# A change to a kernel

A Trainium2 kernel in raw Bass. Each change is traced through the code before it is run; then its result is given, and at the end why.

## The inputs

From the reference program:

~~~python
kernel_name = 'mk_hybrid_d1_jaxref_r8_f1d7cb'
~~~

The reference program's inputs, by name, type and shape:

~~~text
L0_attn_a_hidden_states: float32 [1, 2048, 256]
L0_attn_a_Wq: float32 [256, 384]
L0_attn_a_Wk: float32 [256, 384]
L0_attn_a_Wv: float32 [256, 384]
L0_attn_a_Wa: float32 [256, 6]
L0_attn_a_Wb: float32 [256, 6]
L0_attn_a_Wg: float32 [256, 384]
L0_attn_a_Wo: float32 [384, 256]
L0_attn_a_conv_q: float32 [384, 4]
L0_attn_a_conv_k: float32 [384, 4]
L0_attn_a_conv_v: float32 [384, 4]
L0_attn_a_rms_w: float32 [64]
L0_attn_b_Wq: float32 [256, 256]
L0_attn_b_Wkv: float32 [256, 64]
L0_attn_b_Wk: float32 [64, 256]
L0_attn_b_Wv: float32 [64, 256]
L0_attn_b_Wo: float32 [256, 256]
L0_ffn_gate_up_proj: float32 [8, 352, 256]
L0_ffn_down_proj: float32 [8, 256, 176]
L0_ffn_router_w: float32 [8, 256]
~~~

## The kernel

This version passes the check below. Parts that the changes do not touch are left out, as marked.

~~~python
from contextlib import ExitStack
import numpy as np
import concourse.bass as bass
from concourse import mybir
P = 128
F32 = mybir.dt.float32
F32R = mybir.dt.float32r
BF16 = mybir.dt.bfloat16
I32 = mybir.dt.int32
U32 = mybir.dt.uint32
ALU = mybir.AluOpType
ACT = mybir.ActivationFunctionType
AX = mybir.AxisListType
T, D = 2048, 256
KD = D // P
CH = 512
NCH = T // CH
TPC = CH // P
PAD = 4
EPS = 1e-5
HA, HV, TAPS = 6, 64, 4
# ... lines 22 to 25 left out
SLOT_TILES = 23
HB, HD = 16, 16
LAT = 64
PERSIST = 16
WIN = PERSIST + 2 * P
HG = HB // 2
STK = 3 * HD
# ... lines 33 to 35 left out
def now(it, k=1, n=1):
    return (it + 1) * n + k
def before(it, k=1, n=1):
    return it * n + k
def build(nc, t, out):
    ctx = ExitStack()
    with ctx:
        def sb(name, shape, dt=F32):
            return ctx.enter_context(nc.sbuf_tensor(name, shape, dt))
        def sem(name):
            return ctx.enter_context(nc.semaphore(name))
# ... lines 47 to 51 left out
        xTh = sb("xTh", [P, KD, PAD + T], F32R)
        xTl = sb("xTl", [P, KD, PAD + T], F32R)
        xn = sb("xn", [P, T // P, D])
        stats = sb("stats", [P, TPC, 6])
        meanvar = sb("meanvar", [P, TPC, 2])
        rstd = sb("rstd", [P, TPC])
        vareps = sb("vareps", [P, TPC])
        minus_half = sb("minus_half", [P, 32])
        ident = sb("ident_sb", [P, P])
        bank = [ctx.enter_context(nc.psum_tensor(f"bank{i}", [P, 2, CH], F32)) for i in range(4)]
# ... lines 62 to 65 left out
        def xcols(it, t0=0, n=TPC):
            return x[:, bass.ds(it * (TPC * D) + t0 * D, n * D)]
        class Tail:
            def __init__(self, ph, base=0):
                self.turn0 = 0
                self.base = base
                self.y_ready = early_sem(f"y_ready{ph}")
                self.x_new = early_sem(f"x_new{ph}")
                self.stat_ready = early_sem(f"stat{ph}")
                self.mv_ready = early_sem(f"mv{ph}")
                self.vareps_ready = early_sem(f"vareps{ph}")
                self.rstd_ready = early_sem(f"rstd{ph}")
                self.xn_ready = early_sem(f"xn{ph}")
                self.xT_ready = early_sem(f"xT{ph}")
                self.xh_ready = early_sem(f"xh{ph}")
                self.xl_ready = early_sem(f"xl{ph}")
# ... lines 82 to 112 left out
        def tail_pe(pe, tl, it):
            pe.wait_ge(tl.xn_ready, now(it + tl.turn0, TPC, TPC))
            for k in range(KD):
                for i in range(TPC):
                    last = pe.transpose(psY[:, k, i * P:(i + 1) * P], xn[:, it * TPC + i, k * P:(k + 1) * P], ident[:])
# ... lines 118 to 178 left out
        recurrence(nc, ctx, rec_ctx, rec_wts, x, xn, xTh, xTl, yT, psY, bank, tl, credit, tail_stats_dve, tail_xn_dve, tail_split_dve,
                   tail_pool, tail_pe, tail_act, early_sem, ident, minus_half, m)
        nc.clear_and_free_semaphores(early_sems)
        nc.all_engine_barrier()
        ffn_sems = {}
# ... lines 184 to 191 stand in the diff
def recurrence_weights(nc, ctx, prep, t, sem):
    def sb(name, shape, dt=F32):
        return ctx.enter_context(nc.sbuf_tensor(name, shape, dt))
# ... lines 195 to 197 left out
    woh, wol = sb("woh", [P, GT, D], F32R), sb("wol", [P, GT, D], F32R)
# ... lines 199 to 205 left out
    def pb(name, shape, dt=F32):
        return prep.enter_context(nc.sbuf_tensor(name, shape, dt))
# ... lines 208 to 229 left out
    def load(sp):
        for dst, src in loads:
            sp.dma_start(dst, src).then_inc(a_in, 16)
# ... lines 233 to 245 left out
        for h, l, raw in ((wvh, wvl, wv_raw), (wabh, wabl, wab_raw)):
# ... lines 247 to 265 left out
        for h, l, raw in ((wgh, wgl, wg_raw), (woh, wol, wo_raw)):
# ... lines 267 to 270 left out
def recurrence(nc, octx, ctx, wts, x, xn, xTh, xTl, yT, psY, bank, tl, credit, tail_stats_dve, tail_xn_dve, tail_split_dve,
               tail_pool, tail_pe, tail_act, osem, ident, minus_half, m):
    wfh, wfl, wvh, wvl, wgh, wgl, woh, wol, wabh, wabl, sel, selr, headsum, convv, rmsw, sscale = wts
    with ctx:
        def sb(name, shape, dt=F32):
            return ctx.enter_context(nc.sbuf_tensor(name, shape, dt))
        sem = osem
# ... lines 278 to 328 left out
        with nc.Block() as block:
            @block.tensor
            def _(pe):
                credit(pe, (vg_ready, NVG), (f_ready, 1), (ab_ready, 1), (beta_ready, 1), (alpha_ready, 1),
                       (ss_ready, 1), (rT_ready, 1), (rb_ready, 1), (tl.y_ready, 1), (tl.xT_ready, 1))
                def angles(it, u):
# ... lines 335 to 337 left out
                    for j in range(TAPS):
                        for k in range(KD):
                            cols = bass.ds(it * CH + PAD - TAPS + 1 + j, CH)
                            for wt, xx in ((wfh, xTh), (wfl, xTh), (wfh, xTl)):
                                last = pe.matmul(psV[:, u], wt[:, k, j, u * P:(u + 1) * P], xx[:, k, cols],
# ... lines 343 to 346 left out
                def project(it, dst, wh, wl, c0, c1):
                    n = 0
                    for k in range(KD):
                        cols = bass.ds(it * CH + PAD, CH)
                        for wt, xx in ((wh, xTh), (wl, xTh), (wh, xTl)):
                            last = pe.matmul(dst, wt[:, k, c0:c1], xx[:, k, cols],
# ... lines 353 to 369 left out
                def betas(it):
# ... lines 371 to 374 left out
                    for u in range(UNITS):
                        pe.matmul(psB[:, u], sel[:, 2 + u], sgh[:], start=True, stop=False)
                        last = pe.matmul(psB[:, u], sel[:, 2 + u], sgl[:], start=False, stop=True)
                    last.then_inc(beta_ready, 1)
                def alphas(it):
                    pe.wait_ge(o2_ready, before(it, GT, GT))
                    for u in range(UNITS):
                        pe.matmul(psF[:, u], sel[:, u], sgh[:], start=True, stop=False)
                        last = pe.matmul(psF[:, u], sel[:, u], sgl[:], start=False, stop=True)
                    last.then_inc(alpha_ready, 1)
                def squares(it):
                    for g in range(GT):
                        pe.wait_ge(sq_ready, now(it, g + 1, GT))
                        for i in range(TPC):
                            last = pe.matmul(psB[:, 0, i * HA:(i + 1) * HA], sq[:, g, i * P:(i + 1) * P],
# ... lines 390 to 392 left out
                def rms_transposed(it, ahead):
# ... lines 394 to 396 left out
                    for i in range(TPC):
                        last = pe.transpose(psB[0:HA, 1, i * P:(i + 1) * P], rms[:, i * HA:(i + 1) * HA], ident[:])
                    last.then_inc(rT_ready, 1)
                def rms_spread(it):
                    pe.wait_ge(rl_ready, now(it))
                    for u in range(UNITS):
                        pe.matmul(psF[:, u], selr[0:HA, u], rmsh[:], start=True, stop=False)
                        last = pe.matmul(psF[:, u], selr[0:HA, u], rmsl[:], start=False, stop=True)
                    last.then_inc(rb_ready, 1)
                def project_out(it):
                    pe.wait_ge(ol_ready, now(it))
                    pe.wait_ge(tl.xl_ready, before(it + tl.turn0))
                    for i in range(TPC):
                        n = 0
                        for g in range(GT):
                            for oo, ww in ((oh, woh), (ol, woh), (oh, wol)):
                                last = pe.matmul(yT[:, i * D:(i + 1) * D], oo[:, g, i * P:(i + 1) * P], ww[:, g],
# ... lines 414 to 506 left out
            def _(dve):
# ... lines 508 to 525 left out
                def taps(it, j):
                    for i in range(VT):
                        src = vraw[:, i, PAD - TAPS + 1 + j:PAD - TAPS + 1 + j + CH]
# ... lines 529 to 619 left out
class Routed:
    def __init__(self, nc, octx, t, sem):
        def sb(name, shape, dt=F32):
            return octx.enter_context(nc.sbuf_tensor("f_" + name, shape, dt))
# ... lines 624 to 635 left out
        self.both = sb("both", [P, NE, TH], BF16)
# ... lines 637 to 651 left out
        self.small_in, self.w_in = sem("f_small_in"), sem("f_w_in")
# ... lines 653 to 656 left out
        self.y_out = [sem(f"f_y_out{i}") for i in range(YB)]
        self.got = [sem(f"f_got{i}") for i in range(GB)]
        self.mix_done, self.x_new = sem("f_mix"), sem("f_xnew")
        self.st_done, self.mv_done, self.ve_done, self.rstd_done = sem("f_st"), sem("f_mv"), sem("f_ve"), sem("f_rstd")
        self.xn_done, self.xT_done, self.xh_done, self.xl_done = sem("f_xn"), sem("f_xT"), sem("f_xh"), sem("f_xl")
    def load(self, sp, t):
        sp.dma_start(self.r_raw[:], t["wr"].rearrange("(k p) m -> p k m", p=P)).then_inc(self.small_in, 16)
        sp.dma_start(self.t_raw[:], t["tri"]).then_inc(self.small_in, 16)
        sp.dma_start(self.lower[:], t["lower"].broadcast_to([P, NE * NE])).then_inc(self.small_in, 16)
        sp.dma_start(self.tile_index[:], t["tile"]).then_inc(self.small_in, 16)
        for k in range(KD):
            sp.dma_start(self.gu[:, k], t["wgu"][k * P:(k + 1) * P]).then_inc(self.w_in, 16)
        sp.wait_ge(self.prep, 1)
        for h in range(2):
            sp.dma_start(self.xs[h].rearrange("(t p) d -> p t d", p=P),
                         self.zero[:].unsqueeze(1).broadcast_to([P, SLOT_TILES, D])).then_inc(self.filled, 16)
# ... lines 673 to 676 left out
    def prepare(self, dve):
        dve.wait_ge(self.small_in, 64)
        dve.tensor_copy(self.wr[:, :, 0], self.r_raw[:]).then_inc(self.prep, 1)
        dve.tensor_copy(self.tri[:], self.t_raw[:])
# ... lines 681 to 687 stand in the diff
NTH = T // P // 2
NU = 2 * NTH
NG = 2 * SLOT_TILES
TAKEN, RANKED, COPIED, EXPERTS_KNOWN, SLOTS_KNOWN, DIFF_KNOWN, SHARED = 2, 10, 12, 19, 29, 32, 35
def routed(turn, h, n):
    return (2 * turn + h) * SHARED + n
def tile_no(turn, j):
    return turn * NG + j
def unit_no(turn, c):
# ... lines 697 to 705 stand in the diff
            mm = pe.matmul(dst[:, i * 2 * NE:i * 2 * NE + NE], xTl[:, k, cols], m.wr[:, k, 0],
                           start=False, stop=True, skip_group_check=True)
    mm.then_inc(m.lg_ready, 1)
def pe_ranks(pe, m, turn, h, dst):
    pe.wait_ge(m.route, routed(turn, h, RANKED))
    chosen = m.both[:].rearrange("p e i -> p (e i)")
    pe.matmul(dst[:, 0:NE * NTH], m.tri[:], chosen, start=True, stop=True)
    pe.matmul(dst[:, NE * NTH:2 * NE * NTH], m.ones[:], chosen, start=True, stop=True).then_inc(m.pre_ready, 1)
class Routing:
    def __init__(self, dve, m, turn, h):
        self.dve, self.m, self.turn, self.h, self.n = dve, m, turn, h, 0
# ... lines 717 to 720 left out
    def take(self, src):
# ... lines 722 to 754 left out
    def experts(self):
        dve, m = self.dve, self.m
        self.step(dve.tensor_reduce(m.cnt[:], m.tot[:].rearrange("p (e i) -> p e i", e=NE), AX.X, ALU.add))
        self.step(dve.tensor_scalar(m.tiles_e[:], m.cnt[:], P / 2 - 0.5, 1.0 / P, ALU.add, ALU.mult))
        self.step(dve.tensor_scalar(m.tiles_e[:], m.tiles_e[:], MAGIC, -MAGIC, ALU.add, ALU.add))
        self.step(dve.tensor_tensor_scan(m.ends[:], m.ones8[:, 0:NE], m.tiles_e[:], 0.0, ALU.mult, ALU.add))
        self.step(dve.tensor_tensor(m.past[:], m.tile_index[:].unsqueeze(2).broadcast_to([1, SLOT_TILES, NE]),
                                    m.ends[0:1].unsqueeze(1).broadcast_to([1, SLOT_TILES, NE]), ALU.is_ge))
        self.step(dve.tensor_reduce(m.eidf[:], m.past[:], AX.X, ALU.add))
        self.step(dve.tensor_scalar(m.eid[:, self.h], m.eidf[:], NE - 1.0, 2.0 * FH, ALU.min, ALU.mult))
        assert self.n == EXPERTS_KNOWN
# ... lines 766 to 804 left out
def pool_gather(pool, m, back, turn, c):
    h, i, n = c // NTH, c % NTH, unit_no(turn, c)
    if i == 0:
        for r in range(YB):
            pool.wait_ge(m.y_out[r], 16 * uses(tile_no(turn, (h + 1) * SLOT_TILES), r, YB))
    if n >= GB:
        pool.wait_ge(m.x_new, n - GB + 1)
    for e in range(2):
        pool.indirect_dma_start(back[:, n % GB, e], None, m.ys[h],
                                bass.IndirectOffsetOnAxis(m.slots[:, h, e, i:i + 1], 0)).then_inc(m.got[n % GB], 16)
def pool_deviation(pool, m, vareps, meanvar, rstd, minus_half, c):
    pool.wait_ge(m.mv_done, c + 1)
    pool.tensor_scalar(vareps[:, 0:1], meanvar[:, 0, 1:2], EPS, None, ALU.add).then_inc(m.ve_done, 1)
    pool.wait_ge(m.ve_done, c + 1)
    pool.wait_ge(m.xn_done, c)
    pool.tensor_tensor(rstd[:, 0:1], vareps[:, 0:1], minus_half[:, 0:1], ALU.pow).then_inc(m.rstd_done, 1)
def dve_mix(dve, m, back, xblk, turn, c):
    n = unit_no(turn, c)
    dve.wait_ge(m.got[n % GB], 32 * (n // GB + 1))
    dve.scalar_tensor_tensor(xblk(c), back[:, n % GB, 0], m.share[:, 0, c:c + 1], xblk(c), ALU.mult, ALU.add)\
       .then_inc(m.mix_done, 1)
    dve.wait_ge(m.mix_done, n + 1)
    dve.scalar_tensor_tensor(xblk(c), back[:, n % GB, 1], m.share[:, 1, c:c + 1], xblk(c), ALU.mult, ALU.add)\
       .then_inc(m.x_new, 1)
def dve_unit_stats(dve, m, stats, meanvar, xblk, c):
    dve.wait_ge(m.x_new, c + 1)
    dve.bn_stats(stats[:, 0, :], xblk(c)).then_inc(m.st_done, 1)
    dve.wait_ge(m.st_done, c + 1)
    if c > 0:
        dve.wait_ge(m.rstd_done, c)
    dve.bn_aggr(meanvar[:, 0, :], stats[:, 0, :]).then_inc(m.mv_done, 1)
def dve_unit_norm(dve, m, xn, meanvar, rstd, xblk, c):
    dve.wait_ge(m.rstd_done, c + 1)
    dve.tensor_scalar(xn[:, c], xblk(c), meanvar[:, 0, 0:1], rstd[:, 0:1], ALU.subtract, ALU.mult).then_inc(m.xn_done, 1)
def pe_unit_transposed(pe, m, xn, ident, psZ, c, users=1):
    pe.wait_ge(m.xn_done, c + 1)
    if c >= users:
        pe.wait_ge(m.xl_done, c - users + 1)
    for k in range(KD):
        mm = pe.transpose(psZ[:, k * P:(k + 1) * P], xn[:, c, k * P:(k + 1) * P], ident[:])
    mm.then_inc(m.xT_done, 1)
def act_unit_high(act, m, xTh, psZ, c):
    act.wait_ge(m.xT_done, c + 1)
    act.activation(xTh[:, :, c * P:(c + 1) * P], psZ[:, 0:D].rearrange("p (k c) -> p k c", k=KD), ACT.Copy).then_inc(m.xh_done, 1)
def dve_unit_low(dve, m, xTh, xTl, psZ, c):
    dve.wait_ge(m.xh_done, c + 1)
    dve.tensor_tensor(xTl[:, :, c * P:(c + 1) * P], psZ[:, 0:D].rearrange("p (k c) -> p k c", k=KD),
                      xTh[:, :, c * P:(c + 1) * P].bitcast(F32), ALU.subtract).then_inc(m.xl_done, 1)
def experts(nc, m, back, x, xn, xTh, xTl, stats, meanvar, vareps, rstd, minus_half, bank, osem, sems, ident, last,
            at=None, out=None, stored=None):
# ... lines 855 to 859 left out
    ctx = ExitStack()
    def sem(name):
        if name not in sems:
            sems[name] = osem("f_" + name)
        return sems[name]
    with ctx:
        def sb(name, shape, dt=F32):
            return ctx.enter_context(nc.sbuf_tensor(f"f{turn + 1}_{name}", shape, dt))
# ... lines 868 to 875 left out
            at.raw_in(sb("raw", [P, 1152]))
# ... lines 877 to 886 left out
        def xblk(c):
# ... lines 888 to 895 left out
        with nc.Block() as block:
            @block.sync
            def _(sp):
                def load(j):
                    g = tiles(j)
                    sp.wait_ge(m.sent[j // NT], 256 * (turn + 1))
                    if g >= XB:
                        sp.wait_ge(tx_done, g - XB + 1)
                    sp.dma_start(xin[:, g % XB], m.xs[j // NT][j % NT * P:(j % NT + 1) * P]).then_inc(x_in[g % XB], 16)
# ... lines 905 to 1138 left out
def expert_inputs(a):
    gup = np.asarray(a["L0_ffn_gate_up_proj"])
    lower = (np.arange(NE)[None, :] < np.arange(NE)[:, None]).astype(np.float32).reshape(1, -1)
    return {
        "wgu": gup.transpose(2, 0, 1).reshape(D, NE * 2 * FH),
        "wd": np.concatenate([np.asarray(a["L0_ffn_down_proj"]).transpose(2, 0, 1),
                              np.zeros((FH, NE, 2 * FH - D), np.float32)], 2).reshape(FH, NE * 2 * FH),
        "wr": np.asarray(a["L0_ffn_router_w"]).T,
        "lower": lower,
# ... lines 1148 to 1154 stand in the diff
    SLOTS = HB // 2
    NQUAD = SLOTS // 2
    HV1 = HD + 1
    CG = 32
    SCALE = HD ** -0.5
    LEAD = 2
    ctx = ExitStack()
# ... lines 1162 to 1180 stand in the diff
        VP = sb("VP", [P, NQUAD, 4 * CG])
        OT = sb("OT", [P, NQUAD * P])
        prob = sb("prob", [P, 2, 2, 2 * 2 * P])
        pp = sb("pp", [P, 2 * P])
        m = sb("m", [P, 2, SLOTS])
        mp = sb("mp", [P, 2, SLOTS])
        nm = sb("nm", [P, 2, HB])
        nmT = sb("nmT", [HB, 2, P], F32R)
# ... lines 1189 to 1211 stand in the diff
        k_ready, kh_done, kl_done = sem("b_k"), sem("b_kh"), sem("b_kl")
        v_ready, v_done = sem("b_v"), sem("b_vdone")
        q_in, k_in = [sem("b_q_in0"), sem("b_q_in1")], [sem("b_k_in0"), sem("b_k_in1")]
# ... lines 1215 to 1225 left out
        xn_done, xT_ready, xh_done, xl_done = sem("b_xn"), sem("b_xT"), sem("b_xh"), sem("b_xl")
        def quad(n, u):
            return NQUAD * n + u
        def halves(n):
            return 96 * (n // 2 + 1)
        def ring(n):
            return slice((n % RING) * P, (n % RING + 1) * P)
        def ring2(hc):
            return slice((2 * hc % RING) * P, (2 * hc % RING + 2) * P)
        def xblk(b):
            return x[:, b * D:(b + 1) * D]
        NSTEP = NQUAD + 1
        PERIODS = NB + 4
        PROJ = {}
        for hc in range(1, NHC):
            PROJ[2 * hc - 2, 0] = ("lat", hc)
# ... lines 1242 to 1255 stand in the diff
                        sp.wait_ge(q_pads, 2)
                    if hc >= 3:
                        sp.wait_ge(t_ready, quad(2 * hc - 5, NQUAD))
                    for half in range(2):
                        for blk, src in enumerate((qh, ql, qh)):
                            rows = slice(64 * half + HD * blk, 64 * half + HD * blk + HD)
                            sp.dma_start(QS[rows, :, ring2(hc)].bitcast(F32),
                                         src[64 * half:64 * half + 64].bitcast(F32)).then_inc(q_in[hc % 2], 16)
                def stack_k(hc):
                    sp.wait_ge(kl_done, hc + 1)
                    if hc == 0:
                        sp.wait_ge(k_pads, 2)
                    if hc >= 3:
                        sp.wait_ge(t_ready, quad(2 * hc - 4, NQUAD))
                    for half in range(2):
                        for blk, src in enumerate((kh, kh, kl)):
                            rows = slice(64 * half + HD * blk, 64 * half + HD * blk + HD)
                            sp.dma_start(KS[rows, :, ring2(hc)].bitcast(F32),
                                         src[64 * half:64 * half + 64].bitcast(F32)).then_inc(k_in[hc % 2], 16)
                def max_rows(n):
                    sp.wait_ge(nmt_done, n + 1)
                    for half in range(2):
                        row = 64 * half + 3 * HD
                        sp.dma_start(QS[row:row + 1, :, ring(n)].bitcast(F32),
                                     nmT[half * SLOTS:(half + 1) * SLOTS, n % 2].bitcast(F32)).then_inc(nm_in[n % 2], 16)
# ... lines 1281 to 1284 left out
                for i in range(HB // 2):
                    c = i % 4 * CG
                    sp.dma_start(VP[i * PERSIST:(i + 1) * PERSIST, i // 4:NQUAD:2, c:c + HV1],
                                 V[0:PERSIST, 0].rearrange("p (g i) d -> p g i d", g=2)[:, :, i]).then_inc(vp_in, 16)
                for n in range(PERIODS):
                    if 0 <= n - 1 < NB:
                        max_rows(n - 1)
                    hc = n // 2 + 1
                    if hc < NHC and n % 2 == 0:
                        stack_q(hc)
# ... lines 1295 to 1305 stand in the diff
                                     KS[r:r + STK, :, 0:PERSIST]).then_inc(kp_done, 1)
                    for i in range(NQUAD):
                        c = (2 * i + half) * PERSIST
# ... lines 1309 to 1316 stand in the diff
                    pool.tensor_tensor(rstd[:, 0:1], vareps[:, 0:1], minus_half[:, 0:1], ALU.pow).then_inc(rstd_done, 1)
                def keep(b, u):
                    pool.wait_ge(e_done, quad(b, u + 1))
                    halves_of = prob[:, quad(b, u) % 2].rearrange("p h (i w k) -> p (h i) w k", i=2, w=2)
# ... lines 1321 to 1325 left out
                for n in range(PERIODS):
                    b = n - LEAD
                    for u in range(NSTEP):
                        if 0 <= b < NB and u >= 1:
# ... lines 1330 to 1335 stand in the diff
                    n = 0
                    for k in range(KD):
                        for w, xx in ((wh, xTh), (wl, xTh), (wh, xTl)):
                            mm = pe.matmul(dst, w[name][:, k, c0:c1], xx[:, k, hc * 2 * P:(hc + 1) * 2 * P],
# ... lines 1340 to 1342 left out
                def task(what, hc):
                    if what == "lat":
                        if hc == 0:
                            pe.wait_ge(wl_done, 1)
                        else:
# ... lines 1348 to 1353 stand in the diff
                            pe.wait_ge(wl_done, 2)
                        pe.wait_ge(latl_done, hc + 1)
                        if hc >= 2:
                            pe.wait_ge(nmt_done, 2 * hc - 2)
                        for g in range(KD):
                            mm = project(psJ[:, g * 2 * P:(g + 1) * 2 * P], "bq", g * P, (g + 1) * P, hc)
                        mm.then_inc(q_ready, 1)
                    elif what == "k":
                        if hc == 0:
                            pe.wait_ge(wl_done, 3)
                        pe.wait_ge(ql_done, hc + 1)
                        if 2 * hc - 2 >= 4:
                            pe.wait_ge(xl_done, 2 * hc - 5)
                        for g in range(KD):
                            for n, (w, z) in enumerate(((wh, lath), (wl, lath), (wh, latl))):
                                mm = pe.matmul(psJ[:, g * 2 * P:(g + 1) * 2 * P], w["bk"][:, g * P:(g + 1) * P], z[:],
                                               start=n == 0, stop=n == 2)
                        mm.then_inc(k_ready, 1)
                    else:
                        if hc == 0:
                            pe.wait_ge(wl_done, 4)
# ... lines 1375 to 1382 left out
                def scores(n, u):
# ... lines 1384 to 1396 left out
                    for i in range(2):
                        for half in range(2):
                            rows = slice(64 * half, 64 * half + STK)
# ... lines 1400 to 1423 left out
                def transposed(b, u):
# ... lines 1425 to 1431 left out
                    for i in range(2):
                        for w in range(2):
                            if b == 0 and w == 0:
                                continue
                            for half in range(2):
                                rows = slice(64 * half, 64 * half + 64)
# ... lines 1438 to 1452 left out
                def values_persist(b):
                    if b == 0:
                        pe.wait_ge(pp_zero, 1)
                        pe.wait_ge(vp_in, 16 * HB // 2)
# ... lines 1457 to 1464 left out
                def values(b, u):
# ... lines 1466 to 1468 left out
                    for w in range(2):
                        if b == 0 and w == 0:
                            continue
                        for i in range(2):
                            for half in range(2):
                                j = 2 * i + half
                                c = (2 * i + w) * P
                                mm = pe.matmul(psO[CG * j:CG * j + HV1, u * P:(u + 1) * P], V[:, (b - 1 + w) % RING, 4 * u + j],
                                               prob[:, quad(b, u) % 2, half, c:c + P],
                                               start=False, stop=True, skip_group_check=True)
# ... lines 1479 to 1485 stand in the diff
                    mm.then_inc(o_ready, 1)
                def max_transposed(n):
                    pe.wait_ge(nm_done, n + 1)
                    if n % 2 == 1 and n // 2 + 2 <= NHC - 1:
                        pe.wait_ge(latl_done, n // 2 + 3)
                    elif n % 2 == 0 and n // 2 + 1 <= NHC - 1:
                        pe.wait_ge(kl_done, n // 2 + 2)
                    elif n >= 4:
                        pe.wait_ge(xl_done, n - 3)
                    pe.transpose(psJ[0:HB, 0:P], nm[:, n % 2], ident[:]).then_inc(mt_ready, 1)
                def out_transposed(b):
# ... lines 1497 to 1499 left out
                    for k in range(KD):
                        mm = pe.transpose(psY[:, k * P:(k + 1) * P], on[:, k * P:(k + 1) * P], ident[:])
                    mm.then_inc(oT_ready, 1)
                def project_out(b):
                    pe.wait_ge(ol_done, b + 1)
                    if b == 0:
                        pe.wait_ge(wl_done, 5)
# ... lines 1507 to 1525 left out
                for n in range(PERIODS):
                    b = n - LEAD
                    for u in range(NSTEP):
# ... lines 1529 to 1542 left out
                        if u == 0 and 0 <= b - 1 < NB:
                            values(b - 1, NQUAD - 1)
# ... lines 1545 to 1550 left out
                        if (n, u) in PROJ:
                            task(*PROJ[n, u])
                        if u == 1 and 0 <= n - 1 < NB:
                            max_transposed(n - 1)
                        if u == 3 and 0 <= n - 3 < NB:
# ... lines 1556 to 1561 stand in the diff
                    if what == "lat":
                        act.wait_ge(lat_ready, hc + 1)
                        if hc > 0:
                            act.wait_ge(v_ready, hc)
                        act.activation(lath[:], psJ[0:LAT, 0:2 * P], ACT.Copy).then_inc(lath_done, 1)
                    elif what == "q":
                        act.wait_ge(q_ready, hc + 1)
                        if hc > 0:
                            act.wait_ge(q_in[(hc - 1) % 2], halves(hc - 1))
                        act.activation(qh[:].rearrange("p k c -> p (k c)"), psJ, ACT.Copy).then_inc(qh_done, 1)
                    elif what == "k":
                        act.wait_ge(k_ready, hc + 1)
                        if hc > 0:
                            act.wait_ge(k_in[(hc - 1) % 2], halves(hc - 1))
                        act.activation(kh[:].rearrange("p k c -> p (k c)"), psJ, ACT.Copy).then_inc(kh_done, 1)
                    else:
                        act.wait_ge(v_ready, hc + 1)
                        if hc == 0:
                            act.wait_ge(v_ones, 1)
                        if hc >= 3:
                            act.wait_ge(pv_done, quad(2 * hc - 4, NQUAD))
                        r = 2 * hc % RING
                        act.activation(V[:, r:r + 2, :, 0:HD],
                                       psJ.rearrange("p (j h d) -> p j h d", j=2, d=HD), ACT.Copy).then_inc(v_done, 1)
                def expo(b, u):
# ... lines 1587 to 1589 left out
                    dst = prob[:, quad(b, u) % 2]
# ... lines 1591 to 1600 left out
                def values_out(b):
                    act.wait_ge(pv_done, quad(b, NQUAD))
                    if b > 0:
                        act.wait_ge(o_ready, b)
                    act.activation(OT[:], psO, ACT.Copy).then_inc(ot_done, 1)
                def max_out(n):
# ... lines 1607 to 1609 left out
                    act.activation(nmT[:, n % 2], psJ[0:HB, 0:P], ACT.Copy).then_inc(nmt_done, 1)
                def out_high(b):
                    act.wait_ge(oT_ready, b + 1)
                    if b > 0:
                        act.wait_ge(y_ready, b)
                    act.activation(oTh[:].rearrange("p k c -> p (k c)"), psY[:, 0:D], ACT.Copy).then_inc(oh_done, 1)
                def tail_high(b):
# ... lines 1617 to 1625 stand in the diff
                for n in range(PERIODS):
                    b = n - LEAD
                    for u in range(NSTEP):
                        if 0 <= b < NB:
# ... lines 1630 to 1635 left out
                        if (n, u) in PROJ:
                            task(*PROJ[n, u])
                        if u == 1 and 0 <= n - 1 < NB:
                            max_out(n - 1)
                        if u == 3 and 0 <= n - 3 < NB:
# ... lines 1641 to 1646 stand in the diff
                    if what == "lat":
                        dve.wait_ge(lath_done, hc + 1)
                        dve.tensor_tensor(latl[:], psJ[0:LAT, 0:2 * P], lath[:].bitcast(F32), ALU.subtract).then_inc(latl_done, 1)
                    elif what == "q":
                        dve.wait_ge(qh_done, hc + 1)
                        dve.tensor_tensor(ql[:].rearrange("p k c -> p (k c)"), psJ,
                                          qh[:].rearrange("p k c -> p (k c)").bitcast(F32), ALU.subtract).then_inc(ql_done, 1)
                    elif what == "k":
                        dve.wait_ge(kh_done, hc + 1)
                        dve.tensor_tensor(kl[:].rearrange("p k c -> p (k c)"), psJ,
                                          kh[:].rearrange("p k c -> p (k c)").bitcast(F32), ALU.subtract).then_inc(kl_done, 1)
# ... lines 1658 to 1665 left out
                def maxima_persist(n):
                    if n >= 2:
                        dve.wait_ge(mt_ready, n - 1)
                    if n == 0:
                        dve.wait_ge(m_done, quad(0, NQUAD))
# ... lines 1671 to 1679 left out
                def normalize(b):
# ... lines 1681 to 1685 left out
                    dve.tensor_tensor(on[:].rearrange("p (h d) -> p h d", d=HD), o_heads[:, :, 0:HD],
                                      rinv[:].unsqueeze(2).broadcast_to([P, HB, HD]), ALU.mult).then_inc(on_done, 1)
                def out_low(b):
                    dve.wait_ge(oh_done, b + 1)
                    dve.tensor_tensor(oTl[:].rearrange("p k c -> p (k c)"), psY[:, 0:D],
                                      oTh[:].rearrange("p k c -> p (k c)").bitcast(F32), ALU.subtract).then_inc(ol_done, 1)
                def add_and_stats(b):
                    dve.wait_ge(y_ready, b + 1)
                    dve.tensor_tensor(xblk(b), psY[:, D:2 * D], xblk(b), ALU.add).then_inc(x_new, 1)
                    dve.wait_ge(x_new, b + 1)
                    dve.bn_stats(stats[:, 0, :], xblk(b)).then_inc(st_done, 1)
# ... lines 1697 to 1699 left out
                    dve.bn_aggr(meanvar[:, 0, :], stats[:, 0, :]).then_inc(mv_done, 1)
                def tail_norm(b):
# ... lines 1702 to 1704 left out
                    dve.tensor_scalar(xn[:, b, :], xblk(b), meanvar[:, 0, 0:1], rstd[:, 0:1], ALU.subtract, ALU.mult)\
                       .then_inc(xn_done, 1)
                def tail_low(b):
# ... lines 1708 to 1730 stand in the diff
                        if n < NB:
                            if u < NQUAD:
                                maxima(n, u)
                            else:
                                maxima_persist(n)
                        if (n, u) in PROJ:
                            task(*PROJ[n, u])
# ... lines 1738 to 1742 left out
                            if 0 <= n - 4 < NB:
                                tail_norm(n - 4)
                        if u == 3 and 0 <= n - 4 < NB:
# ... lines 1746 to 1751 stand in the diff
    mask = np.stack([np.where(r > c, 0.0, MASKED), np.where(r <= c, 0.0, MASKED)], 1)
    order = np.arange(D).reshape(D // 64, 4, HD).transpose(0, 2, 1).reshape(-1)
    heads = [g_ * 8 + half * 4 + j for j in range(4) for g_ in range(2) for half in range(2)]
    byslot = np.concatenate([np.arange(h * HD, (h + 1) * HD) for h in heads])
    return {"bq": g("Wq")[:, order], "bkv": g("Wkv"), "bk": g("Wk")[:, order], "bv": g("Wv")[:, byslot],
            "bo": g("Wo")[byslot],
            "bmask": mask.astype(np.float32), "blater": (c > r).astype(np.int32)}
def kernel(**inputs):
# ... lines 1760 to 1763 left out
    t = {n[3:]: nc.dram_tensor(n, v.shape, mybir.dt.from_np(v.dtype), kind="ExternalInput").ap()
         for n, v in arrays.items()}
    out = nc.dram_tensor("out_dram", (T, D), F32, kind="ExternalOutput").ap()
# ... lines 1767 to 1769 left out
~~~

## The check

Each version is built for the chip and then run in the instruction-level simulator with its race detector on. The run must end, and the outputs must be finite and agree with the reference within bounds. A version can fail by a data race, a semaphore race, a deadlock, NaN or inf, wrong values, a read of memory that it has not written, or a refusal by the build. The simulator fills memory that was never written with NaN and refuses most reads of bytes that still belong to an earlier tile. The race detector takes semaphore waits and drains, with what follows from them, as order. Queue order serves between TensorE's matmuls and transposes, except in the row-tile case below; on another engine it does not order a compute instruction's write after an earlier compute instruction's read, whatever the distance. It also counts as data races, when nothing orders them, two engines on one PSUM bank and 32-partition quadrant, reads included; two matmuls from different row tiles of one tiling mode into one bank and quadrant; and two Pool instructions in which different Q7 cores both read or both write the same 16 partitions, the cores being counted from each operand's start partition. A wait on an engine's compute instruction covers its earlier compute instructions. Most reads of SBUF or PSUM bytes last written under another tensor's name are refused, padding included.

## Change 1, to the kernel above

~~~diff
--- before.py
+++ after.py
@@ -184,8 +184,10 @@
         stored = sem("stored")
         back = sb("back", [P, GB, 2, D])
         common = (x, xn, xTh, xTl, stats, meanvar, vareps, rstd, minus_half, bank, sem)
-        experts(nc, m, back, *common, ffn_sems, ident, last=False)
-        attention(nc, t, m, *common, ident)
+        with ExitStack() as at_ctx:
+            at = AttentionConstants(nc, at_ctx, t, sem)
+            experts(nc, m, back, *common, ffn_sems, ident, last=False, at=at)
+            attention(nc, at, m, back, *common, ident)
         experts(nc, m, back, *common, ffn_sems, ident, last=True, out=out, stored=stored)
 def heads_of_tile(u):
     return [p // 32 if u == 0 else 4 + (p % 64) // 32 for p in range(P)]
@@ -681,7 +683,7 @@
         dve.wait_ge(self.prep, 4)
         dve.tensor_tensor(self.wr[:, :, 1], self.r_raw[:], self.wr[:, :, 0].bitcast(F32), ALU.subtract)
 HOIST = (False, False)
-SPREAD_COMBINE = False
+SPREAD_COMBINE = True
 RANKS_AT, SHARES_AT = 3, 8
 WEIGHT_STEPS = (9, 10, 11, 12, 15)
 YB, GB = 3, 3
@@ -697,9 +699,9 @@
     return turn * NU + c
 def uses(n, i, ring):
     return (n - 1 - i) // ring + 1 if n > i else 0
-def pe_logits(pe, m, xTh, xTl, h, dst, skip=0):
+def pe_logits(pe, m, xTh, xTl, h, dst):
     for i in range(NTH):
-        cols = slice(skip + (h * NTH + i) * P, skip + (h * NTH + i + 1) * P)
+        cols = slice((h * NTH + i) * P, (h * NTH + i + 1) * P)
         for k in range(KD):
             pe.matmul(dst[:, i * 2 * NE:(i + 1) * 2 * NE], xTh[:, k, cols], m.wr[:, k].rearrange("p a e -> p (a e)"),
                       start=k == 0, stop=True, skip_group_check=True)
@@ -1148,7 +1150,61 @@
         "tri": np.triu(np.ones((P, P), np.float32), 1),
         "tile": np.arange(SLOT_TILES, dtype=np.float32).reshape(1, -1),
     }
-def attention(nc, t, routing, x, xn, xTh, xTl, stats, meanvar, vareps, rstd, minus_half, bank, sem, ident):
+class AttentionConstants:
+    names = ("bkv", "bq", "bk", "bv", "bo")
+    def __init__(self, nc, ctx, t, osem):
+        def sb(name, shape, dt=F32):
+            return ctx.enter_context(nc.sbuf_tensor("b_" + name, shape, dt))
+        def sem(name):
+            return osem("b_" + name)
+        shapes = {"bkv": [P, KD, LAT], "bq": [P, KD, D], "bk": [LAT, D], "bv": [LAT, D], "bo": [P, KD, D]}
+        self.src = t
+        self.wh = {n: sb(n + "h", shapes[n], F32R) for n in self.names}
+        self.wl = {n: sb(n + "l", shapes[n], F32R) for n in self.names}
+        self.maskf = sb("maskf", [P, 2, P])
+        self.maskT = sb("maskT", [P, 2, P], BF16)
+        self.eye = sb("eye", [P, P], BF16)
+        self.eye8 = sb("eye8", [P, HB // 2, PERSIST], BF16)
+        self.later = sb("later", [P, P], I32)
+        self.QS, self.KS = sb("QS", [P, HB // 2, 6 * P], F32R), sb("KS", [P, HB // 2, 6 * P], F32R)
+        self.w_in = {n: sem("in_" + n) for n in self.names}
+        self.mask_in, self.wh_done, self.wl_done = sem("mask_in"), sem("wh"), sem("wl")
+        self.q_pads, self.k_pads, self.masks_done = sem("q_pads"), sem("k_pads"), sem("masks")
+    def raw_in(self, flat):
+        self.raw = {"bkv": flat[:, 0:128].rearrange("p (k c) -> p k c", k=KD),
+                    "bq": flat[:, 128:640].rearrange("p (k c) -> p k c", k=KD),
+                    "bk": flat[0:LAT, 640:896], "bv": flat[0:LAT, 896:1152],
+                    "bo": flat[:, 128:640].rearrange("p (k c) -> p k c", k=KD)}
+    def load(self, sp):
+        for n in self.names[:-1]:
+            src = self.src[n].rearrange("(k p) m -> p k m", p=P) if n in ("bq", "bkv") else self.src[n]
+            sp.dma_start(self.raw[n], src).then_inc(self.w_in[n], 16)
+        sp.dma_start(self.maskf[:], self.src["bmask"]).then_inc(self.mask_in, 16)
+        sp.dma_start(self.later[:], self.src["blater"]).then_inc(self.mask_in, 16)
+    def load_last(self, sp):
+        sp.wait_ge(self.wl_done, 2)
+        sp.dma_start(self.raw["bo"], self.src["bo"].rearrange("(k p) m -> p k m", p=P)).then_inc(self.w_in["bo"], 16)
+    def weight_high(self, act, i):
+        n = self.names[i]
+        act.wait_ge(self.w_in[n], 16)
+        act.activation(self.wh[n][:], self.raw[n], ACT.Copy).then_inc(self.wh_done, 1)
+    def weight_low(self, dve, i):
+        n = self.names[i]
+        dve.wait_ge(self.wh_done, i + 1)
+        dve.tensor_tensor(self.wl[n][:], self.raw[n], self.wh[n][:].bitcast(F32), ALU.subtract).then_inc(self.wl_done, 1)
+    def constants(self, dve, ident):
+        dve.wait_ge(self.mask_in, 32)
+        dve.tensor_copy(self.maskT[:], self.maskf[:]).then_inc(self.masks_done, 1)
+        dve.tensor_copy(self.eye[:], ident[:]).then_inc(self.masks_done, 1)
+        dve.tensor_copy(self.eye8[:], ident[:, 0:PERSIST].unsqueeze(1).broadcast_to([P, HB // 2, PERSIST])).then_inc(self.masks_done, 1)
+    def pads(self, pool):
+        for rows in (slice(32, 64), slice(96, 128)):
+            pool.memset(self.KS[rows].bitcast(F32), 1.0).then_inc(self.k_pads, 1)
+        for rows in (slice(32, 64), slice(96, 128)):
+            pool.memset(self.QS[rows].bitcast(F32), 0.0).then_inc(self.q_pads, 1)
+        pool.wait_ge(self.k_pads, 2)
+        pool.wait_ge(self.q_pads, 2)
+def attention(nc, at, routing, back, x, xn, xTh, xTl, stats, meanvar, vareps, rstd, minus_half, bank, sem, ident):
     NB = T // P
     NHC = NB // 2
     RING = 6
@@ -1162,19 +1218,11 @@
     with ctx:
         def sb(name, shape, dt=F32):
             return ctx.enter_context(nc.sbuf_tensor("b_" + name, shape, dt))
-        shapes = {"bkv": [P, KD, LAT], "bq": [P, KD, D], "bk": [LAT, D], "bv": [LAT, D], "bo": [P, KD, D]}
-        wh = {n: sb(n + "h", shapes[n], F32R) for n in shapes}
-        wl = {n: sb(n + "l", shapes[n], F32R) for n in shapes}
-        maskf = sb("maskf", [P, 2, P])
-        maskT = sb("maskT", [P, 2, P], BF16)
-        eye = sb("eye", [P, P], BF16)
-        eye8 = sb("eye8", [P, HB // 2, PERSIST], BF16)
-        later = sb("later", [P, P], I32)
+        wh, wl, maskT, eye, eye8, later, QS, KS = at.wh, at.wl, at.maskT, at.eye, at.eye8, at.later, at.QS, at.KS
+        wl_done, masks_done, q_pads, k_pads = at.wl_done, at.masks_done, at.q_pads, at.k_pads
         lath, latl = sb("lath", [LAT, 2 * P], F32R), sb("latl", [LAT, 2 * P], F32R)
         qh, ql = sb("qh", [P, KD, 2 * P], F32R), sb("ql", [P, KD, 2 * P], F32R)
         kh, kl = sb("kh", [P, KD, 2 * P], F32R), sb("kl", [P, KD, 2 * P], F32R)
-        QS = sb("QS", [P, SLOTS, RING * P], F32R)
-        KS = sb("KS", [P, SLOTS, RING * P], F32R)
         KP = sb("KP", [P, SLOTS, 2 * PERSIST], F32R)
         KPT = sb("KPT", [P, SLOTS, P], F32R)
         V = sb("V", [P, RING, HB, HV1])
@@ -1189,23 +1237,13 @@
         rinv = sb("rinv", [P, HB])
         on = sb("on", [P, D])
         oTh, oTl = sb("oTh", [P, KD, P], F32R), sb("oTl", [P, KD, P], F32R)
-        flat = prob[:].rearrange("p a b c -> p (a b c)")
-        raw = {"bkv": flat[:, 0:128].rearrange("p (k c) -> p k c", k=KD),
-               "bq": flat[:, 128:640].rearrange("p (k c) -> p k c", k=KD),
-               "bk": flat[0:LAT, 640:896], "bv": flat[0:LAT, 896:1152],
-               "bo": flat[:, 1152:1664].rearrange("p (k c) -> p k c", k=KD)}
         psS, psT = bank[0], bank[1]
         psO, psJ = bank[2][:, 0], bank[2][:, 1]
         psY, psX = bank[3][:, 0], bank[3][:, 1]
         own_s = psS[:].rearrange("p h (i w k) -> p h i w k", i=2, w=2)
         own_t = psT[:].rearrange("p h (i w k) -> p h i w k", i=2, w=2)
         o_heads = psX.rearrange("p (h s) -> p h s", s=CG)
-        w_in = {n: sem("b_in_" + n) for n in shapes}
-        mask_in = sem("b_mask_in")
-        wh_done, wl_done = sem("b_wh"), sem("b_wl")
-        q_pads, k_pads = sem("b_q_pads"), sem("b_k_pads")
         v_ones, kp_zero, vp_zero = sem("b_v_ones"), sem("b_kp_zero"), sem("b_vp_zero")
-        masks_done = sem("b_masks")
         kp_done, vp_in = sem("b_kp"), sem("b_vp_in")
         lat_ready, lath_done, latl_done = sem("b_lat"), sem("b_lath"), sem("b_latl")
         q_ready, qh_done, ql_done = sem("b_q"), sem("b_qh"), sem("b_ql")
@@ -1242,14 +1280,15 @@
             PROJ[2 * hc - 2, 2] = ("q", hc)
             PROJ[2 * hc - 2, 4] = ("k", hc)
             PROJ[2 * hc - 1, 2] = ("v", hc)
+        def step_of(s):
+            return s // NSTEP, s % NSTEP
+        UNIT = {step_of(2 + i): NTH + i for i in range(NTH)}
+        UNIT_NORM = {step_of(3 + i): NTH + i for i in range(NTH)}
+        UNIT_TURNED = {step_of(4 + i): NTH + i for i in range(NTH)}
+        UNIT_LOW = {step_of(5 + i): NTH + i for i in range(NTH)}
         with nc.Block() as block:
             @block.sync
             def _(sp):
-                for n in shapes:
-                    sp.dma_start(raw[n], t[n].rearrange("(k p) m -> p k m", p=P) if n in ("bq", "bkv", "bo") else t[n])\
-                      .then_inc(w_in[n], 16)
-                sp.dma_start(maskf[:], t["bmask"]).then_inc(mask_in, 16)
-                sp.dma_start(later[:], t["blater"]).then_inc(mask_in, 16)
                 def stack_q(hc):
                     sp.wait_ge(ql_done, hc + 1)
                     if hc == 0:
@@ -1295,11 +1334,15 @@
                         stack_k(hc)
             @block.gpsimd
             def _(pool):
-                pool.memset(QS[32:64].bitcast(F32), 0.0).then_inc(q_pads, 1)
-                pool.memset(KS[32:64].bitcast(F32), 1.0).then_inc(k_pads, 1)
-                pool.memset(KS[96:128].bitcast(F32), 1.0).then_inc(k_pads, 1)
+                pool.memset(V[:], 1.0).then_inc(v_ones, 1)
+                for c in range(NTH, NTH + GB - 1):
+                    pool_gather(pool, routing, back, 0, c)
+                pool.memset(KP[:].bitcast(F32), 0.0).then_inc(kp_zero, 1)
+                pool.memset(KPT[:].bitcast(F32), 0.0).then_inc(kp_zero, 1)
                 pool.wait_ge(k_in[0], 96)
                 pool.wait_ge(kp_zero, 2)
+                for c in range(NTH, NTH + GB - 1):
+                    pool.wait_ge(routing.got[c % GB], 32 * (c // GB + 1))
                 for half in range(2):
                     r = 64 * half
                     pool.tensor_copy(KP[r:r + STK, :, half * PERSIST:(half + 1) * PERSIST],
@@ -1309,8 +1352,11 @@
                         pool.tensor_copy(KPT[r:r + STK + 1].rearrange("p (g i) c -> p g i c", g=2)[:, :, i, c:c + PERSIST],
                                          KS[r:r + STK + 1].rearrange("p (g i) c -> p g i c", g=2)[:, :, i, 0:PERSIST])\
                             .then_inc(kp_done, 1)
+                pool.wait_ge(kp_done, 2 * (NQUAD + 1))
                 def rstd_of(b):
                     pool.wait_ge(mv_done, b + 1)
+                    if b == 0:
+                        pool.wait_ge(routing.xn_done, NU)
                     pool.tensor_scalar(vareps[:, 0:1], meanvar[:, 0, 1:2], EPS, None, ALU.add).then_inc(ve_done, 1)
                     pool.wait_ge(ve_done, b + 1)
                     pool.wait_ge(xn_done, b)
@@ -1330,6 +1376,11 @@
                             keep(b, u - 1)
                         if u == 1 and 0 <= n - 4 < NB:
                             rstd_of(n - 4)
+                        if (n, u) in UNIT:
+                            c = UNIT[n, u]
+                            if c + GB - 1 < NU:
+                                pool_gather(pool, routing, back, 0, c + GB - 1)
+                            pool_deviation(pool, routing, vareps, meanvar, rstd, minus_half, c)
             @block.tensor
             def _(pe):
                 def project(dst, name, c0, c1, hc):
@@ -1348,6 +1399,8 @@
                             pe.wait_ge(v_done, hc)
                         if 2 * hc - 2 >= 5:
                             pe.wait_ge(xl_done, 2 * hc - 6)
+                        if hc == NHC // 2:
+                            pe.wait_ge(routing.xl_done, NU)
                         project(psJ[0:LAT, 0:2 * P], "bkv", 0, LAT, hc).then_inc(lat_ready, 1)
                     elif what == "q":
                         if hc == 0:
@@ -1479,7 +1532,9 @@
                     mm.then_inc(pv_done, 1)
                 def values_back(b):
                     pe.wait_ge(ot_done, b + 1)
-                    if b > 0:
+                    if b == 0:
+                        pe.wait_ge(routing.xl_done, NU)
+                    else:
                         pe.wait_ge(on_done, b)
                     for u in range(NQUAD):
                         mm = pe.transpose(psX[:, u * P:(u + 1) * P], OT[:, u * P:(u + 1) * P], ident[:])
@@ -1556,6 +1611,9 @@
                             out_transposed(n - 3)
                         if u == 3 and 0 <= n - 4 < NB:
                             tail_transposed(n - 4)
+                        if (n, u) in UNIT_TURNED:
+                            c = UNIT_TURNED[n, u]
+                            pe_unit_transposed(pe, routing, xn, ident, bank[3][:, c % 2], c, users=2)
             @block.scalar
             def _(act):
                 def task(what, hc):
@@ -1617,9 +1675,6 @@
                     act.wait_ge(xT_ready, b + 1)
                     act.activation(xTh[:, :, b * P:(b + 1) * P], psJ[:, 0:D].rearrange("p (k c) -> p k c", k=KD), ACT.Copy)\
                        .then_inc(xh_done, 1)
-                for i, n in enumerate(shapes):
-                    act.wait_ge(w_in[n], 16)
-                    act.activation(wh[n][:], raw[n], ACT.Copy).then_inc(wh_done, 1)
                 for what in ("lat", "q", "k", "v"):
                     task(what, 0)
                 act.wait_ge(wl_done, 5)
@@ -1641,6 +1696,9 @@
                             out_high(n - 3)
                         if u == 3 and 0 <= n - 4 < NB:
                             tail_high(n - 4)
+                        if (n, u) in UNIT_TURNED:
+                            c = UNIT_TURNED[n, u]
+                            act_unit_high(act, routing, xTh, bank[3][:, c % 2], c)
             @block.vector
             def _(dve):
                 def task(what, hc):
@@ -1708,23 +1766,12 @@
                     dve.wait_ge(xh_done, b + 1)
                     dve.tensor_tensor(xTl[:, :, b * P:(b + 1) * P], psJ[:, 0:D].rearrange("p (k c) -> p k c", k=KD),
                                       xTh[:, :, b * P:(b + 1) * P].bitcast(F32), ALU.subtract).then_inc(xl_done, 1)
-                dve.memset(QS[96:128].bitcast(F32), 0.0).then_inc(q_pads, 1)
-                for i, n in enumerate(shapes):
-                    dve.wait_ge(wh_done, i + 1)
-                    dve.tensor_tensor(wl[n][:], raw[n], wh[n][:].bitcast(F32), ALU.subtract).then_inc(wl_done, 1)
-                    if n == "bq":
-                        task("lat", 0)
-                task("q", 0)
-                task("k", 0)
-                dve.memset(V[:], 1.0).then_inc(v_ones, 1)
-                dve.memset(KP[:].bitcast(F32), 0.0).then_inc(kp_zero, 1)
-                dve.memset(KPT[:].bitcast(F32), 0.0).then_inc(kp_zero, 1)
+                for what in ("lat", "q", "k"):
+                    task(what, 0)
+                for r in range(YB):
+                    dve.wait_ge(routing.y_out[r], 16 * uses(tile_no(0, NG), r, YB))
                 dve.memset(VP[:], 0.0).then_inc(vp_zero, 1)
                 dve.memset(pp[:], 0.0).then_inc(pp_zero, 1)
-                dve.wait_ge(mask_in, 32)
-                dve.tensor_copy(maskT[:], maskf[:]).then_inc(masks_done, 1)
-                dve.tensor_copy(eye[:], ident[:]).then_inc(masks_done, 1)
-                dve.tensor_copy(eye8[:], ident[:, 0:PERSIST].unsqueeze(1).broadcast_to([P, HB // 2, PERSIST])).then_inc(masks_done, 1)
                 for n in range(PERIODS):
                     b = n - LEAD
                     for u in range(NSTEP):
@@ -1746,6 +1793,14 @@
                             tail_low(n - 4)
                         if u == 4 and 0 <= n - 3 < NB:
                             out_low(n - 3)
+                        if (n, u) in UNIT_LOW:
+                            c = UNIT_LOW[n, u]
+                            dve_unit_low(dve, routing, xTh, xTl, bank[3][:, c % 2], c)
+                        if (n, u) in UNIT_NORM:
+                            dve_unit_norm(dve, routing, xn, meanvar, rstd, xblk, UNIT_NORM[n, u])
+                        if (n, u) in UNIT:
+                            dve_mix(dve, routing, back, xblk, 0, UNIT[n, u])
+                            dve_unit_stats(dve, routing, stats, meanvar, xblk, UNIT[n, u])
 def attention_inputs(a):
     g = lambda n: np.asarray(a["L0_attn_b_" + n])
     r, c = np.arange(P)[:, None], np.arange(P)[None, :]
~~~

### Trace

1. Hunks in order.
- `build`: creates `at` in `at_ctx`; the first `experts` gets `at=at`; `attention` gets `at` and `back`.
- `SPREAD_COMBINE = True`; `pe_logits` loses `skip`.
- `AttentionConstants`: `wh`, `wl`, masks, `QS`, `KS` now live across `experts`; `raw` sits in the experts tensor `raw` [P, 1152], with `bo` reusing columns 128:640; `pads` runs four Pool memsets.
- `attention`: the old allocations, loads, weight splits and mask copies go; the tables `UNIT`, `UNIT_NORM`, `UNIT_TURNED`, `UNIT_LOW` cover units 8 to 15.
- Pool: memsets of `V`, `KP`, `KPT`; gathers into `back`; `pool_deviation`; new waits.
- PE: waits on `routing.xl_done`; unit transposes into `bank[3][:, c % 2]`.
- ACT and DVE: unit high, low, norm, mix and stats; a `y_out` wait ahead of the `VP` and `pp` memsets.

2. `raw` reuse. `load_last` waits `wl_done >= 2`, the DVE read of `raw["bq"]`, which itself waited `wh_done >= 2`, the ACT read. Both readers precede the `bo` write. `names` puts `bkv, bq, bk, bv, bo` at counts 1 to 5, which matches PE's waits on `wl_done` 1 to 5. The calls of `load`, `weight_high`, `weight_low`, `constants` and `pads`, and the combine of units 0 to 7, are in lines left out.

3. Schedule. NSTEP = 5, NTH = 8, NU = 16. For i = 0..7, unit 8+i has mix at step 2+i, norm at 3+i, transpose at 4+i, low at 5+i. Unit 15: mix (1,4), norm (2,0), transpose (2,1), low (2,2).
Inside one DVE step the order is low(c-2), norm(c-1), mix(c), stats(c). Norm(c-1) waits `rstd_done >= c`, from Pool's deviation of step s-1, which waits `mv_done >= c` from DVE step s-1. No link points to a later step.

4. A cycle through PE? `values_back(0)` waits `routing.xl_done >= 16`, raised at DVE (2,2), which needs PE's transpose of unit 15 at (2,1). `values(0, 3)` is issued at `u == 0` with b-1 = 0, so n = 3, and `values_back(0)` waits `ot_done >= 1`, which follows it. That is after (2,1) in PE order. The lat task with hc = 4 stands at (6,0). Pool's `rstd_of(0)` at (4,1) waits `xn_done >= 16`, raised at (2,0). None of these closes a loop.
Pool's prologue waits `k_in[0] >= 96`, which needs DVE's prologue tasks only, so DVE's wait for `rstd_done` at step 3 can be met.

5. `back` ring, GB = 3. Prologue gathers c = 8, 9 into slots 2, 0 after `x_new >= 6, 7`. At UNIT c the gather is c+2: c = 8 gives 10, slot 1, wait `x_new >= 8`; c = 11 gives 13, slot 1, wait 11, the mix of unit 10; c = 13 gives 15, slot 0, wait 13. Each wait is the second mix of the previous tenant. `got` waits: c = 8 needs 96 on `got[2]` (units 2, 5, 8), c = 9 needs 128 on `got[0]` (0, 3, 6, 9). The next gather on a semaphore is issued only after the mix that waited, so the counts are unambiguous.
For c = 8, `i == 0` and Pool waits all `y_out` up to tile 46, which orders the read of `m.ys[1]`.

6. Shared statistics. `bn_stats` for c overwrites `stats` after `bn_aggr` of c-1: norm(c-1) waited `rstd_done >= c`, which follows `mv_done >= c`. Does `bn_aggr(c)` overwrite `meanvar` while norm(c-1) reads it? It waits `st_done >= c+1`, a later DVE instruction than norm(c-1), and a wait on an engine's compute instruction covers its earlier compute instructions. `rstd` is rewritten after `xn_done >= c`. `vareps` for c is written after `mv_done >= c+1`, which followed `rstd_done >= c`. Attention's own `stats` write at n >= 4 waits `x_new`, a later DVE instruction, and `rstd_of(0)` has its `xn_done >= 16`.

7. Bank 3. `psY` and `psX` are the two halves, one 2 KiB bank each. Unit c is transposed after `xl_done >= c-1`, the DVE read by unit c-2 of the same half, which followed ACT's read. ACT and DVE on one half are ordered by `xh_done`; neighbouring units use different banks. The first attention write of `psX` waits `xl_done >= 16`; `psY` is first written in `out_transposed(0)`, later on PE and from `on`, which descends from `o_ready`. For unit 8 the wait is unit 6's low; which bank unit 6 used is left out, and all compute of the earlier block precedes this block.
`xTh` columns of units 8 to 15 are first read at hc = 4, behind the new wait; `q` of hc = 4 follows `latl_done`.

8. Pool neighbours. The check counts two Pool instructions in which different cores both write the same 16 partitions, cores counted from each operand's start partition.
- `pads`: `KS[32:64]` and `KS[96:128]`, then `QS[32:64]` and `QS[96:128]`, with no wait between. Partitions 32:64 are always core 0 and 1, partitions 96:128 likewise core 0 and 1; equal starts give equal cores, and the two ranges are disjoint. No pair conflicts, and the closing waits separate them from full-width instructions after. What precedes `pads` on Pool is left out.
- Prologue: `memset(V)`, `memset(KP)`, `memset(KPT)` all start at 0 with equal cores. The copies start at 0 and 64; the half at 64 writes partitions 64:113 with core 0 upward, where the memsets used core 4 upward. `wait_ge(kp_zero, 2)` covers both memsets and the earlier `memset(V)`.
- The gathers read `m.slots` from partition 0; the added `got` waits put them ahead of the copies.
- After the copies, `wait_ge(kp_done, 10)`: with SLOTS = 8, NQUAD = 4, the loop gives 2 x (1 + 4) = 10 increments. It separates them from `pool_deviation` and later gathers.
- `keep` starts at b = 0, n = 2, u >= 1, step 11; the last gather is at step 7, and its mix precedes DVE step 9.

9. Reused bytes. Attention's new tensors take the space freed by the experts context, and the `y_out` stores may still read it. `memset(V)` is Pool's first instruction and stands before the `y_out` waits of `pool_gather(8)`; `KP` and `KPT` come after them, and `VP`, `pp` after DVE's `y_out` wait. Do `V`, `lath`, `qh`, `kh` overlap the store buffers? Order of allocation puts `V` after about 49 KiB (`lath` to `kl` 10 KiB, `KP` 1, `KPT` 4, so 15 KiB; the 49 was wrong, `QS` and `KS` have moved out). The experts allocations, lines 868 to 875, are left out, so the overlap cannot be formed. The same holds for `prob`, `OT`, `m`.

10. Space. `QS` and `KS` are 8 x 768 x 4 = 24,576 bytes each; `wh` and `wl` 6,656 bytes each; masks about 2.5 KiB; `raw` 4,608 bytes. About 68 KiB more is live during the first `experts`. The resident total is left out and cannot be summed.

11. Removed waits. `mask_in`, `w_in` and `wh_done` move with their instructions. `v_ones` still reaches 1 and ACT's first `V` write waits on it; `q_pads` and `k_pads` still reach 2. ACT's `wl_done >= 5` remains harmless. No new Pool operand is in PSUM.

12. Weighing. No printed line shows a certain fault. The open risks, in order: SBUF space at build, an early write over store buffers still in flight, a miscount in the unseen experts code. The riskiest visible access is the unit transpose into bank 3, closed by `pe.wait_ge(m.xl_done, c - users + 1)` and `pe.wait_ge(routing.xl_done, NU)`. The forecast is a pass, with moderate confidence.

Verdict before the run: it passes the check (chance of passing: 57 in 100).

### Result

The version passed the check. It also gave the right result on a Trainium2 chip.

## Why change 1 passed

A near version failed with a data race:

~~~text
RaceCondition: Serialization hazard (Pool instruction with Q7 core 0 reading SBUF partitions 64-79 then Pool instruction with Q7 core 4 reading SBUF partitions 64-79): the earlier instruction is Pool instruction #117 and engine Pool is only synchronized with Pool instructions through #107 when the current instruction issues; two Q7 cores both reading, or both writing, the same 16 SBUF partitions at the same time can corrupt data and hang the Pool engine (seen on trn2 hardware). Make the Pool engine wait for the earlier instruction's completion before it issues the current one.
Earlier instruction:
[cut]
~~~

From that version to this one:

~~~diff
--- before.py
+++ after.py
@@ -1353,4 +1353,5 @@
                                          KS[r:r + STK + 1].rearrange("p (g i) c -> p g i c", g=2)[:, :, i, 0:PERSIST])\
                             .then_inc(kp_done, 1)
+                pool.wait_ge(kp_done, 2 * (NQUAD + 1))
                 def rstd_of(b):
                     pool.wait_ge(mv_done, b + 1)
~~~

The riskiest place was the Pool queue in attention's prologue. The change puts full-width Pool work (the gathers and `pool_deviation`) right behind the copies out of `KS`. The rule comes from the check and the message: two Pool instructions may not read, or write, the same 16 partitions through different Q7 cores without a wait or an explicit drain, cores being counted from each operand's start partition. With `r = 64 * half` and half = 1, the copy from `KS[r:r + STK + 1]` starts at partition 64, so core 0 reads 64-79. An operand starting at partition 0 reads 64-79 through core 4. That is the message's pair. The later instruction is cut; it is likely the gather of unit 10 or `pool_deviation` of unit 8, at step (0,2).

`pool.wait_ge(kp_done, 2 * (NQUAD + 1))` waits for 2 x 5 = 10 increments, all the copies, and closes it. Before the change, the next Pool work was `keep`, whose `e_done` wait likely followed PE's wait on `kp_done` (lines left out). No printed line gives `mv_done >= 9` such a link.

The Trainium skill (GPSIMD Engine Reference) says consecutive Pool instructions are no barrier between cores. On trn2 this has been seen to corrupt data and hang the engine, as the message says; no chip run of the near version is shown.

The trace in hindsight. Step 8 decided it: it counted the cores from the start partition and found that `wait_ge(kp_done, 10)` separates the copies from `pool_deviation` and later gathers, the line the near version lacked. Step 12 named bank 3 as the riskiest access instead. At least two details of the trace are false, and neither of these changes the outcome. Step 3 puts low(c-2) in the DVE step of mix(c); with `UNIT` at 2 + i and `UNIT_LOW` at 5 + i it is low(c-3). Step 8 says that the last gather's mix precedes DVE step 9; unit 15's mix stands in step 9 itself, (1,4), which is still before `keep` at step 11. Step 9 withdrew its "49 KiB" for 15 KiB, and 2 + 8 + 1 + 4 gives 15. Steps 2, 7, 9 and 10 rested on left-out lines, as did step 4's placing of `values_back(0)`. The pass settles the SBUF space, the early writes over store buffers and the unseen counts in `experts`.

To carry over. When new Pool instructions are placed behind Pool copies whose operands start at partition 64, count the cores from each operand's start partition, for reads as well as writes. Check that a wait or an explicit drain that covers the copies stands between them, as the wait on their full count does here.
